# A change to a kernel

A Trainium2 kernel in Tile for eight cores. Each change is traced through the code before it is run; then its result is given, and at the end why.

## The inputs

From the reference program:

~~~python
kernel_name = 'mk_recurrent_d1_jaxref_r8_fd75f4'
~~~

The reference program's inputs, by name, type and shape, before any split over the cores:

~~~text
L0_attn_hidden: bfloat16 [2, 1024, 128]
L0_attn_norm1_w: bfloat16 [128]
L0_attn_norm2_w: bfloat16 [128]
L0_attn_g_wq: bfloat16 [128, 128]
L0_attn_g_kv_down: bfloat16 [128, 32]
L0_attn_g_k_up: bfloat16 [32, 32]
L0_attn_g_v_up: bfloat16 [32, 32]
L0_attn_g_wo: bfloat16 [128, 128]
L0_attn_l_wq: bfloat16 [128, 128]
L0_attn_l_wk: bfloat16 [128, 32]
L0_attn_l_wv: bfloat16 [128, 32]
L0_attn_l_wo: bfloat16 [128, 128]
L0_ffn_router_weight: bfloat16 [8, 128]
L0_ffn_router_bias: bfloat16 [8]
L0_ffn_gate_up_proj: bfloat16 [8, 512, 128]
L0_ffn_gate_up_proj_bias: bfloat16 [8, 512]
L0_ffn_down_proj: bfloat16 [8, 128, 256]
L0_ffn_down_proj_bias: bfloat16 [8, 128]
~~~

## The kernel

This version passes the check below.

~~~python
import numpy as np
import ml_dtypes
import concourse.bass as bass
from concourse import mybir
F32 = mybir.dt.float32
I32 = mybir.dt.int32
BF = mybir.dt.bfloat16
AF = mybir.ActivationFunctionType
ALU = mybir.AluOpType
AX = mybir.AxisListType
CORES = ("core_a", "core_b", "hbm")
G4 = ("core_b", "hbm")
GROUPS = [list(range(8))]
def input_shard_spec():
    return {
        "L0_attn_hidden": ("core_a", None, None),
        "L0_attn_g_wq": (None, G4),
        "L0_attn_g_k_up": (None, G4),
        "L0_attn_g_v_up": (None, G4),
        "L0_ffn_gate_up_proj": (CORES, None, None),
        "L0_ffn_gate_up_proj_bias": (CORES, None),
        "L0_ffn_down_proj": (CORES, None, None),
    }
def _rope_table(pos, base):
    inv = 1.0 / base ** (np.arange(0, 8, 2, dtype=np.float32) / np.float32(8))
    ang = pos[:, None].astype(np.float32) * inv[None, :].astype(np.float32)
    c, s = np.cos(ang), np.sin(ang)
    C = np.repeat(c, 2, axis=1)
    S = np.stack([-s, s], axis=-1).reshape(len(pos), 8)
    return np.stack([C, S], axis=1).astype(np.float32)
def _tables():
    g = _rope_table(np.arange(1024), 1000000.0).reshape(8, 128, 2, 8).transpose(1, 0, 2, 3)
    l = _rope_table(np.arange(288), 10000.0).reshape(3, 96, 2, 8).transpose(1, 0, 2, 3)
    cons = np.zeros((128, 176), np.float32)
    cons[:, :128] = g.reshape(128, 128)
    cons[:96, 128:] = l.reshape(96, 48)
    per = np.zeros((8, 128, 336), ml_dtypes.bfloat16)
    flags = np.zeros((8, 128, 8), np.float32)
    for c in range(8):
        b, j = divmod(c, 4)
        flags[c, :, 4 * b:4 * b + 4] = 1.0
        for kt, (q0, w) in enumerate(QW):
            kk = 96 * kt + np.arange(96)[:, None]
            qq = q0 + np.arange(w)[None, :]
            d = qq - kk
            m = (d >= 0) & (d < 32)
            if j == 0:
                m &= kk >= 32
            per[c, :96, QOFF[kt]:QOFF[kt] + w] = m
    per[:, :, 320:336] = flags.view(ml_dtypes.bfloat16)
    return cons, per
QW = ((32, 96), (96, 128), (192, 96))
QOFF = (0, 96, 224)
SCALE = float(1 / np.sqrt(8))
PMAX = float(7.0 * (1.0 + np.tanh(0.851 * 7.0)))
LATE = 5
def kernel(tc, ins, outs):
    nc = tc.nc
    cons_np, per_np = _tables()
    dr = dict(cons=nc.inline_tensor(cons_np, name="ropec"), per=nc.inline_tensor(per_np, name="percore"))
    with tc.sbuf_pool(name="sb", bufs=1) as sb, tc.sbuf_pool(name="wk", bufs=2) as wk, \
            tc.psum_pool(name="ps", bufs=1) as ps:
        aw = sb.tile([128, 8, 768], BF, name="aw")
        got = sb.tile([32, 8, 288], BF, name="got")
        ao = sb.tile([128, 2, 8, 128], BF, name="ao")
        with tc.manual_schedule():
            with tc.collective(replica_groups=GROUPS, shared_outs=[aw[:], got[:], ao[:, 0], ao[:, 1]], sems=4) as cc:
                _body(tc, nc, ins, outs[0], dr, sb, wk, ps, cc, aw, got, ao)
def _body(tc, nc, ins, out, dr, sb, wk, ps, cc, aw, got, ao):
    V, A, T, P = nc.vector, nc.scalar, nc.tensor, nc.gpsimd
    x = ins["L0_attn_hidden"][0]
    r_w, r_a, r_o0, r_o1 = cc.sems
    def S_(dt=F32, n=1024):
        return ps.tile([128, n], dt, name="s", tag="s", bufs=2)
    def F_(dt=F32, n=512):
        return ps.tile([128, n], dt, name="f", tag="f", bufs=3)
    def tl(shape, dt, name):
        return sb.tile(shape, dt, name=name)
    def fill(eng, ap, val):
        two = np.array([val, val], ml_dtypes.bfloat16).view(np.float32)[0]
        eng.memset(ap.bitcast(F32), float(two))
    xa = tl([128, 8, 128], BF, "xa")
    xr = x.rearrange("(t p) d -> p t d", p=128)
    n1 = tl([128, 1], BF, "n1")
    wg = tl([128, 64], BF, "wg")
    kvu = tl([32, 16], BF, "kvu")
    cons = tl([128, 176], F32, "cons")
    nc.sync.dma_start(out=xa[:, 0:4], in_=xr[:, 0:4])
    nc.scalar.dma_start(out=n1[:], in_=ins["L0_attn_norm1_w"][:].unsqueeze(1))
    nc.sync.dma_start(out=wg[:, 32:64], in_=ins["L0_attn_g_kv_down"][:, :])
    nc.scalar.dma_start(out=wg[:, 0:32], in_=ins["L0_attn_g_wq"][:, :])
    nc.sync.dma_start(out=kvu[:, 0:8], in_=ins["L0_attn_g_k_up"][:, :])
    nc.scalar.dma_start(out=kvu[:, 8:16], in_=ins["L0_attn_g_v_up"][:, :])
    nc.sync.dma_start(out=xa[:, 4:8], in_=xr[:, 4:8])
    nc.sync.dma_start(out=cons[:], in_=dr["cons"][:, :])
    tabg = cons[:, 0:128].rearrange("p (t c d) -> p t c d", t=8, c=2)
    tabl = cons[0:96, 128:176].rearrange("p (t c d) -> p t c d", t=3, c=2)
    we = tl([128, 4, 128], BF, "we")
    wd = tl([128, 256], BF, "wd")
    gub = tl([128, 4], BF, "gub")
    nc.sync.dma_start(out=we[:], in_=ins["L0_ffn_gate_up_proj"][0].rearrange("(c p) d -> p c d", p=128))
    nc.sync.dma_start(out=gub[:], in_=ins["L0_ffn_gate_up_proj_bias"][0].rearrange("(c p) -> p c", p=128))
    nc.sync.dma_start(out=wd[:], in_=ins["L0_ffn_down_proj"][0])
    pid = nc.sync.partition_id()
    j = pid % 4
    xf = tl([128, 2, 128], BF, "xf")
    nc.sync.dma_start(out=xf[:], in_=x[bass.ds(j * 256, 256), :].rearrange("(t p) d -> p t d", p=128))
    xh = tl([32, 128], BF, "xh")
    nc.sync.dma_start(out=xh[:], in_=x[bass.ds((j * 256 + 992) % 1024, 32), :])
    rw = tl([8, 128], BF, "rw")
    nc.sync.dma_start(out=rw[:], in_=ins["L0_ffn_router_weight"][:, :])
    rb = tl([1, 8], BF, "rb")
    nc.sync.dma_start(out=rb[:], in_=ins["L0_ffn_router_bias"][:].unsqueeze(0))
    db = tl([8, 128], BF, "db")
    nc.sync.dma_start(out=db[:], in_=ins["L0_ffn_down_proj_bias"][:, :])
    per = tl([128, 336], BF, "per")
    nc.sync.dma_start(out=per[:], in_=dr["per"][bass.ds(pid, 1)].rearrange("o p f -> p (o f)"))
    flg = per[0:32, 320:336].bitcast(F32)
    wo4 = tl([32, 4, 128], BF, "wo4")
    nc.sync.dma_start(out=wo4[:], in_=ins["L0_attn_g_wo"].rearrange("(g p) d -> p g d", p=32))
    n2 = tl([128, 1], BF, "n2")
    nc.sync.dma_start(out=n2[:], in_=ins["L0_attn_norm2_w"][:].unsqueeze(1))
    wl = tl([128, 192], BF, "wl")
    nc.sync.dma_start(out=wl[:, 0:128], in_=ins["L0_attn_l_wq"][:, :])
    nc.sync.dma_start(out=wl[:, 128:160], in_=ins["L0_attn_l_wk"][:, :])
    nc.sync.dma_start(out=wl[:, 160:192], in_=ins["L0_attn_l_wv"][:, :])
    wo2 = tl([128, 128], BF, "wo2")
    nc.sync.dma_start(out=wo2[:], in_=ins["L0_attn_l_wo"][:, :])
    onec = tl([128, 1], BF, "onec")
    V.memset(onec[:], 1.0)
    scr = tl([128, 2], F32, "scr")
    A.activation(scr[:, 0:1], onec[:], AF.Sqrt)
    wm = tl([128, 512], BF, "wm")
    fill(V, wm[:], 0.0)
    eye = tl([128, 128], BF, "eye")
    fill(P, eye[:], 0.0)
    P.affine_select(out=eye[:], in_=eye[:], compare_op=ALU.not_equal, fill=1.0, base=0,
                    pattern=[[-1, 128]], channel_multiplier=1)
    cen = tl([128, 128], BF, "cen")
    V.tensor_scalar(cen[:], eye[:], -1.0 / 128, None, op0=ALU.add)
    zq = tl([128, 8, 4, 32], BF, "zq")
    zk = tl([128, 8, 4, 32], BF, "zk")
    va = tl([128, 8, 16], BF, "va")
    fill(V, zq[:].rearrange("p t h d -> p (t h d)"), 0.0)
    fill(V, zk[:].rearrange("p t h d -> p (t h d)"), 0.0)
    fill(P, va[:].rearrange("p t d -> p (t d)"), 1.0)
    cm = tl([128, 128], BF, "cm")
    fill(P, cm[:], 0.0)
    P.affine_select(out=cm[:], in_=cm[:], compare_op=ALU.is_ge, fill=-30000.0, base=0,
                    pattern=[[1, 128]], channel_multiplier=-1)
    kz = tl([128, 4, 1024], BF, "kz")
    eyef = tl([128, 128], F32, "eyef")
    P.tensor_copy(eyef[:], eye[:])
    one = tl([1, 128], BF, "one")
    P.memset(one[:], 1.0)
    mine = tl([32, 8, 288], BF, "mine")
    P.memset(mine[:, :, 0:32], 0.0)
    w2 = tl([128, 352], BF, "w2")
    n2f = tl([128, 1], F32, "n2f")
    wo8 = tl([32, 8, 128], BF, "wo8")
    zl = tl([96, 3, 4, 4, 32], BF, "zl")
    zlk = tl([96, 3, 4, 32], BF, "zlk")
    vl = tl([96, 3, 4, 160], BF, "vl")
    ol = tl([96, 160], BF, "ol")
    vl40 = vl[:].rearrange("p t g (i s) -> p t g i s", s=40)
    ol40 = ol[:].rearrange("p (i s) -> p i s", s=40)
    fill(P, zl[:].rearrange("p t i g d -> p (t i g d)"), 0.0)
    fill(P, zlk[:].rearrange("p t g d -> p (t g d)"), 0.0)
    fill(P, ol[:], 0.0)
    P.memset(ol40[:, :, 0:8], 1.0)
    fill(P, vl[:].rearrange("p t g c -> p (t g c)"), 0.0)
    acc = ps.tile([128, 512], F32, name="acc")
    def warm(n, w=512):
        for _ in range(n):
            T.matmul(acc[:, 0:w], lhsT=wm[:, 0:128], rhs=wm[:, 0:w], start=True, stop=True)
    def newton(y, u, p, n):
        it = wk.tile([128, 64], I32, name="rs_i")[0:p, 0:n]
        t1 = wk.tile([128, 64], F32, name="rs_t")[0:p, 0:n]
        V.tensor_single_scalar(it, u.bitcast(I32), 1, op=ALU.arith_shift_right)
        yield
        V.tensor_scalar(it, it, -1.0, float(0x5F3759DF), op0=ALU.mult, op1=ALU.add)
        yield
        y0 = it.bitcast(F32)
        for k in range(2):
            V.tensor_tensor(t1, y0, y0, op=ALU.mult)
            yield
            V.scalar_tensor_tensor(t1, t1, -0.5, u, op0=ALU.mult, op1=ALU.mult)
            yield
            V.scalar_tensor_tensor(y, t1, 1.5, y0, op0=ALU.add, op1=ALU.mult)
            yield
            y0 = y
    warm(4)
    mn = tl([128, 128], BF, "mn")
    V.tensor_scalar(mn[:], cen[:], n1[:], None, op0=ALU.mult)
    pw = F_()
    T.matmul(pw[0:32, 64:192], lhsT=wg[:, 32:64], rhs=mn[:], start=True, stop=True)
    T.matmul(pw[:, 0:32], lhsT=mn[:], rhs=wg[:, 0:32], start=True, stop=True)
    kdT = tl([32, 128], BF, "kdT")
    A.copy(kdT[:], pw[0:32, 64:192])
    w1 = tl([128, 88], BF, "w1")
    xT = tl([128, 1024], BF, "xT")
    qT = tl([128, 1024], BF, "qT")
    kT = tl([128, 1024], BF, "kT")
    st = tl([128, 11, 6], F32, "st")
    mv = tl([128, 11, 2], F32, "mv")
    uu = tl([128, 8, 6], F32, "uu")
    t5 = tl([128, 8], F32, "t5")
    rr = tl([128, 8, 6], F32, "rr")
    uo = tl([128, 3], F32, "uo")
    ro = tl([128, 3], F32, "ro")
    nm = tl([128, 3], F32, "nm")
    P.memset(uo[:], 1.0)
    sq = tl([128, 8, 40], F32, "sq")
    ra = tl([128, 8, 40], F32, "ra")
    rb_ = tl([128, 8, 40], F32, "rb_")
    ms = tl([128, 8, 5], F32, "ms")
    H = (slice(0, 4), slice(4, 8))
    qk4 = lambda ap: ap.rearrange("p t (h d) -> p t h d", d=8)
    tb = lambda hf, c: tabg[:, H[hf], c].unsqueeze(2).to_broadcast([128, 4, 5, 8])
    def xt_front(hf):
        p = F_(BF, 1024)
        for t in range(4):
            T.transpose(p[:, t * 128:(t + 1) * 128], xa[:, 4 * hf + t], eye[:])
        return p
    def stats(hf):
        for t in range(4 * hf, 4 * hf + 4):
            V.bn_stats(st[:, t], xa[:, t])
        for t in range(4 * hf, 4 * hf + 4):
            V.bn_aggr(mv[:, t], st[:, t])
    ppv = [S_()[:, 0:512].rearrange("p (t c) -> p t c", t=4) for _ in range(2)]
    def proj(hf):
        for t in range(4):
            T.matmul(ppv[hf][:, t, 0:88], lhsT=xT[:, (4 * hf + t) * 128:(4 * hf + t + 1) * 128], rhs=w1[:],
                     start=True, stop=True)
        A.activation(sq[:, H[hf]], ppv[hf][:, :, 0:40], AF.Square)
    p0 = xt_front(0)
    A.copy(xT[:, 0:512], p0[:, 0:512])
    stats(0)
    T.matmul(pw[:, 32:48], lhsT=kdT[:], rhs=kvu[:], start=True, stop=True)
    sw_in = pw[:, 0:40].rearrange("p (c two) -> p c two", two=2)
    sw_out = w1[:, 40:80].rearrange("p (c two) -> p c two", two=2)
    V.tensor_copy(sw_out[:, :, 0], sw_in[:, :, 1])
    V.tensor_copy(sw_out[:, :, 1], sw_in[:, :, 0])
    V.tensor_copy(w1[:, 0:40], pw[:, 0:40])
    V.tensor_copy(w1[:, 80:88], pw[:, 40:48])
    proj(0)
    p1 = xt_front(1)
    A.copy(xT[:, 512:1024], p1[:, 0:512])
    stats(1)
    proj(1)
    wc = tl([128, 4, 128], BF, "wc")
    P.tensor_tensor(wc[:], we[:], we[:, :, 0:1].to_broadcast([128, 4, 128]), op=ALU.subtract)
    P.tensor_copy(wc[:, 0:2, 0:1], gub[:, 0:2].unsqueeze(2))
    P.tensor_scalar(wc[:, 2:4, 0:1], gub[:, 2:4].unsqueeze(2), 1.0, None, op0=ALU.add)
    fill(P, kz[:].rearrange("p h n -> p (h n)"), 0.0)
    mw = tl([128, 768], BF, "mw")
    pe = F_(BF, 1024)
    for c in range(2):
        T.transpose(pe[:, 512 + c * 128:512 + (c + 1) * 128], wd[:, c * 128:(c + 1) * 128], eye[:])
    for c in range(4):
        T.transpose(pe[:, c * 128:(c + 1) * 128], wc[:, c], eye[:])
    V.tensor_reduce(ms[:, H[0]], qk4(sq[:, H[0]]), axis=AX.X, op=ALU.add)
    V.tensor_tensor(qk4(ra[:, H[0]]), qk4(ppv[0][:, :, 0:40]), tb(0, 0), op=ALU.mult)
    V.tensor_scalar(uu[:, :, 5], mv[:, 0:8, 1], 1.0 + 1e-6, 1e-11, op0=ALU.mult, op1=ALU.add)
    V.tensor_reduce(ms[:, H[1]], qk4(sq[:, H[1]]), axis=AX.X, op=ALU.add)
    V.tensor_scalar(t5[:], uu[:, :, 5], 1e-6, None, op0=ALU.mult)
    V.tensor_tensor(qk4(rb_[:, H[0]]), qk4(ppv[0][:, :, 40:80]), tb(0, 1), op=ALU.mult)
    V.scalar_tensor_tensor(uu[:, :, 0:5], ms[:], 0.125, t5[:].unsqueeze(2).to_broadcast([128, 8, 5]),
                           op0=ALU.mult, op1=ALU.add)
    P.tensor_tensor(ra[:, H[0]], ra[:, H[0]], rb_[:, H[0]], op=ALU.add)
    A.activation(rr[:], uu[:], AF.Sqrt)
    A.activation(scr[:, 1:2], onec[:], AF.Exp)
    A.copy(mw[:], pe[:, 0:768])
    inc_w = cc.remote_dma_broadcast_einops(aw[:], mw[:], remote_sem=r_w, repeat="R p f -> S p R f")
    V.tensor_tensor(qk4(ra[:, H[1]]), qk4(ppv[1][:, :, 0:40]), tb(1, 0), op=ALU.mult)
    rf = rr[:].rearrange("p t c -> p (t c)")
    V.reciprocal(rf, rf)
    def norm_k(hf):
        V.tensor_tensor(zk[:, H[hf], :, 0:8], ra[:, H[hf], 32:40].unsqueeze(2).to_broadcast([128, 4, 4, 8]),
                        rr[:, H[hf], 4:5].unsqueeze(3).to_broadcast([128, 4, 4, 8]), op=ALU.mult)
    def norm_q(hf, eng=V):
        eng.tensor_tensor(zq[:, H[hf], :, 0:8], qk4(ra[:, H[hf]])[:, :, 0:4],
                          rr[:, H[hf], 0:4].unsqueeze(3).to_broadcast([128, 4, 4, 8]), op=ALU.mult)
    def norm_v(hf):
        V.tensor_tensor(va[:, H[hf], 0:8], ppv[hf][:, :, 80:88],
                        rr[:, H[hf], 5:6].to_broadcast([128, 4, 8]), op=ALU.mult)
    def turn(hf, z):
        pk = F_(BF, 1024)
        for t in range(4):
            T.transpose(pk[:, t * 128:(t + 1) * 128], z[:, 4 * hf + t].rearrange("p h d -> p (h d)"), eye[:])
        return pk
    norm_k(0)
    pk = turn(0, zk)
    norm_q(0)
    pq = turn(0, zq)
    A.copy(kT[:, 0:512], pk[:, 0:512])
    norm_v(0)
    for t in range(2):
        V.bn_stats(st[:, 8 + t], xf[:, t])
    V.bn_stats(st[0:32, 10], xh[:])
    V.tensor_copy(qT[:, 0:512], pq[:, 0:512])
    V.tensor_tensor(qk4(rb_[:, H[1]]), qk4(ppv[1][:, :, 40:80]), tb(1, 1), op=ALU.mult)
    norm_v(1)
    V.tensor_tensor(ra[:, H[1]], ra[:, H[1]], rb_[:, H[1]], op=ALU.add)
    norm_k(1)
    norm_q(1)
    xn = tl([128, 3, 128], F32, "xn")
    for t in range(2):
        V.bn_aggr(mv[:, 8 + t], st[:, 8 + t])
    V.bn_aggr(mv[0:32, 10], st[0:32, 10])
    V.tensor_scalar(uo[:, 0:2], mv[:, 8:10, 1], 1e-5, None, op0=ALU.add)
    V.tensor_scalar(uo[0:32, 2:3], mv[0:32, 10:11, 1], 1e-5, None, op0=ALU.add)
    for _ in newton(ro[:], uo[:], 128, 3):
        pass
    for t in range(2):
        V.tensor_scalar(xn[:, t], xf[:, t], mv[:, 8 + t, 0:1], ro[:, t:t + 1],
                        op0=ALU.subtract, op1=ALU.mult)
    V.tensor_scalar(xn[0:32, 2], xh[:], mv[0:32, 10, 0:1], ro[0:32, 2:3], op0=ALU.subtract, op1=ALU.mult)
    def prep1():
        pk, pq = turn(1, zk), turn(1, zq)
        yield
        V.tensor_copy(kT[:, 512:1024], pk[:, 0:512])
        V.tensor_copy(qT[:, 512:1024], pq[:, 0:512])
        for h in range(4):
            nc.sync.dma_start(out=kz[32 * h:32 * h + 32, h], in_=kT[32 * h:32 * h + 32, :])
        yield
    xnT = tl([128, 288], BF, "xnT")
    xnF = tl([128, 256], BF, "xnF")
    xnTf = tl([128, 288], F32, "xnTf")
    rwT = tl([128, 8], F32, "rwT")
    top = tl([128, 2, 8], F32, "top")
    cw = tl([128, 2, 8], F32, "cw")
    ew = tl([128, 2, 8], F32, "ew")
    nmx = tl([128, 2], F32, "nmx")
    ssum = tl([128, 2], F32, "ssum")
    cwh = tl([128, 2, 8], F32, "cwh")
    cwb = tl([128, 2, 8], BF, "cwb")
    cT = tl([8, 256], BF, "cT")
    y = tl([128, 2, 128], F32, "y")
    hT = tl([128, 8, 2, 256], BF, "hT")
    gg = tl([128, 2, 128], F32, "gg")
    def own():
        prw = F_(BF, 1024)
        T.transpose(prw[:, 0:8], rw[:], eye[0:8, 0:8])
        pxn = F_()
        T.transpose(pxn[:, 0:32], xn[0:32, 2], eyef[0:32, 0:32])
        for t in range(2):
            T.transpose(pxn[:, 32 + t * 128:160 + t * 128], xn[:, t], eyef[:])
        yield
        V.tensor_copy(rwT[:], prw[:, 0:8])
        V.tensor_copy(xnTf[:], pxn[:, 0:288])
        V.tensor_copy(xnF[:], xnTf[:, 32:288])
        P.memset(xnF[0:1, :], 1.0)
        P.tensor_copy(xnT[:], xnTf[:])
        yield
        plg = F_()
        for t in range(2):
            T.matmul(plg[:, t * 8:t * 8 + 8], lhsT=xnTf[:, 32 + t * 128:160 + t * 128], rhs=rwT[:],
                     start=True, stop=False)
            T.matmul(plg[:, t * 8:t * 8 + 8], lhsT=one[0:1, :], rhs=rb[:], start=False, stop=True)
        for t in range(2):
            V.max(top[:, t], plg[:, t * 8:t * 8 + 8])
        P.tensor_scalar(nmx[:], top[:, :, 0], -1.0, None, op0=ALU.mult)
        yield
        for t in range(2):
            A.activation(ew[:, t], plg[:, t * 8:t * 8 + 8], AF.Exp, bias=nmx[:, t:t + 1])
        yield
        for t in range(2):
            V.scalar_tensor_tensor(cw[:, t], plg[:, t * 8:t * 8 + 8], top[:, t, 3:4], ew[:, t],
                                   op0=ALU.is_ge, op1=ALU.mult)
        V.tensor_reduce(ssum[:], cw[:], axis=AX.X, op=ALU.add)
        V.reciprocal(ssum[:], ssum[:])
        V.tensor_tensor(cwb[:], cw[:], ssum[:].unsqueeze(2).to_broadcast([128, 2, 8]), op=ALU.mult)
        V.tensor_scalar(ssum[:], ssum[:], 0.5, None, op0=ALU.mult)
        V.tensor_tensor(cwh[:], cw[:], ssum[:].unsqueeze(2).to_broadcast([128, 2, 8]), op=ALU.mult)
        yield
        pct = F_(BF, 1024)
        for t in range(2):
            T.transpose(pct[0:8, t * 128:(t + 1) * 128], cwb[:, t], eye[:])
        V.tensor_copy(cT[:], pct[0:8, 0:256])
        yield
        py = F_()
        for t in range(2):
            T.matmul(py[:, t * 128:(t + 1) * 128], lhsT=cT[:, t * 128:(t + 1) * 128], rhs=db[:],
                     start=True, stop=True)
        V.tensor_copy(y[:], py[:, 0:256].rearrange("p (t d) -> p t d", t=2))
        yield
    def ffn():
        cc.wait_inc(r_w, inc_w, acquire=[aw[:]])
        pg, pu, po, th, uc, wide = {}, {}, {}, {}, {}, {}
        def st_a(e, dst, o):
            if e < LATE or e == 7:
                dst[e] = F_()
            else:
                if o == 256:
                    wide[e] = S_()
                dst[e] = wide[e][:, 2 * o:2 * o + 512]
            for c in range(2):
                T.matmul(dst[e][:, c * 256:(c + 1) * 256], lhsT=aw[:, e, o + c * 128:o + (c + 1) * 128],
                         rhs=xnF[:], start=True, stop=True)
        def st_b(e):
            th[e] = wk.tile([128, 512], BF, name="th")
            A.activation(th[e][:], pg[e][:], AF.Tanh, scale=0.851)
            uc[e] = wk.tile([128, 512], BF, name="uc")
            if e < LATE:
                V.tensor_scalar(uc[e][:], pu[e][:], 8.0, -6.0, op0=ALU.min, op1=ALU.max)
            else:
                A.copy(uc[e][:], pu[e][:])
                V.tensor_scalar(uc[e][:], uc[e][:], 8.0, -6.0, op0=ALU.min, op1=ALU.max)
        def st_c(e):
            g = wk.tile([128, 512], BF, name="gm")
            V.scalar_tensor_tensor(g[:], th[e][:], 1.0, pg[e][:], op0=ALU.add, op1=ALU.mult)
            V.tensor_scalar(g[:], g[:], PMAX, None, op0=ALU.min)
            (P if e < LATE else V).tensor_tensor(hT[:, e].rearrange("p c n -> p (c n)"), g[:], uc[e][:], op=ALU.mult)
        def st_d(e):
            po[e] = F_()
            for t in range(2):
                for c in range(2):
                    T.matmul(po[e][:, t * 128:(t + 1) * 128], lhsT=hT[:, e, c, t * 128:(t + 1) * 128],
                             rhs=aw[:, e, 512 + c * 128:512 + (c + 1) * 128], start=(c == 0), stop=(c == 1))
        def st_e(e):
            if e < LATE - 2:
                for t in range(2):
                    V.scalar_tensor_tensor(y[:, t], po[e][:, t * 128:(t + 1) * 128], cwh[:, t, e:e + 1], y[:, t],
                                           op0=ALU.mult, op1=ALU.add)
                return
            yt = wk.tile([128, 2, 128], F32, name="yt")
            for t in range(2):
                A.activation(yt[:, t], po[e][:, t * 128:(t + 1) * 128], AF.Copy, scale=cwh[:, t, e:e + 1])
            P.tensor_tensor(y[:], y[:], yt[:], op=ALU.add)
        for e in range(LATE):
            st_a(e, pu, 256)
            if e > 1:
                st_e(e - 2)
            yield
            st_a(e, pg, 0)
            yield
            st_b(e)
            if e > 0:
                st_d(e - 1)
            yield
            st_c(e)
            yield
        yield "late"
        for e in (LATE, LATE + 1):
            st_a(e, pu, 256)
            st_a(e, pg, 0)
        for k in range(LATE, 10):
            if k < 8:
                st_b(k)
            st_e(k - 2)
            if k < 8:
                st_c(k)
            if k == LATE + 1:
                st_a(7, pu, 256)
                st_a(7, pg, 0)
            if k < 9:
                st_d(k - 1)
            yield
        thy = tl([128, 2, 128], F32, "thy")
        A.activation(thy[:], y[:], AF.Tanh, scale=0.5)
        V.scalar_tensor_tensor(gg[:], thy[:], 1.0, y[:], op0=ALU.add, op1=ALU.mult)
        P.tensor_scalar(gg[:], gg[:], 0.5, None, op0=ALU.mult)
    def local_weights():
        P.tensor_copy(n2f[:], n2[:])
        P.tensor_scalar(w2[:, 0:160], wl[:, 0:160], n2f[:], None, op0=ALU.mult)
        P.tensor_scalar(w2[:, 320:352], wl[:, 160:192], n2f[:], None, op0=ALU.mult)
        w2i = w2[:, 0:160].rearrange("p (c two) -> p c two", two=2)
        w2s = w2[:, 160:320].rearrange("p (c two) -> p c two", two=2)
        yield
        P.tensor_copy(w2s[:, :, 0], w2i[:, :, 1])
        P.tensor_copy(w2s[:, :, 1], w2i[:, :, 0])
        yield
        for b in range(2):
            P.tensor_tensor(wo8[:, 4 * b:4 * b + 4], wo4[:],
                            flg[:, 4 * b:4 * b + 4].unsqueeze(2).to_broadcast([32, 4, 128]), op=ALU.mult)
            yield
    accv = acc[:, 0:288].rearrange("p (q h c) -> p q h c", q=8, h=4)
    att = tl([128, 8, 4, 8], BF, "att")
    rden = tl([128, 8, 4], F32, "rden")
    def score(qc, kb, hp):
        off = max(0, kb * 128 - qc * 512)
        w = 512 - off
        qs = qc * 512 + off
        sc = S_()
        scv = sc[:].rearrange("p (h c) -> p h c", h=2)
        diag = kb >= 4 * qc
        for i in range(2):
            h = 2 * hp + i
            rows = slice(32 * h, 32 * h + 32) if qc == 0 else slice(0, 128)
            kk = kT if qc == 0 else kz[:, h]
            T.matmul(scv[:, i, 0:w], lhsT=kk[rows, kb * 128:(kb + 1) * 128], rhs=qT[rows, qs:qs + w],
                     start=True, stop=not diag)
        if diag:
            for i in range(2):
                T.matmul(scv[:, i, 0:128], lhsT=eye[:], rhs=cm[:], start=False, stop=True)
        pt = wk.tile([128, 2, 512], BF, name="pt", bufs=5)
        A.activation(pt[:, :, 0:w], scv[:, :, 0:w], AF.Exp, scale=SCALE)
        return off, w, pt
    def close(jj):
        qs = slice(2 * jj, 2 * jj + 2)
        V.reciprocal(rden[:, qs], accv[:, qs, :, 8])
        V.tensor_tensor(att[:, qs], accv[:, qs, :, 0:8], rden[:, qs].unsqueeze(3).to_broadcast([128, 2, 4, 8]),
                        op=ALU.mult)
        yield
        pt = F_(BF, 1024)
        for t in range(2):
            T.transpose(pt[0:32, t * 128:(t + 1) * 128], att[:, 2 * jj + t].rearrange("p h d -> p (h d)"), eye[:])
        yield
        V.tensor_copy(mine[:, jj, 32:288], pt[0:32, 0:256])
        if jj < 3:
            V.tensor_copy(mine[:, jj + 1, 0:32], pt[0:32, 224:256])
        P.tensor_copy(mine[:, 4 + jj, 32:288], mine[:, jj, 32:288])
        if jj < 3:
            P.tensor_copy(mine[:, jj + 5, 0:32], mine[:, jj + 1, 0:32])
        yield
    g_p1, g_own, g_ffn, g_lw = prep1(), own(), ffn(), local_weights()
    steps = [(qc, kb, hp) for qc in range(2) for kb in range(4 * qc + 4) for hp in range(2)]
    plan = {0: [g_p1], 1: [g_p1], 2: [], 3: [g_own], 4: [g_own], 5: [g_own, g_lw]}
    for si in range(6, 24):
        plan[si] = [g_own, g_ffn, g_lw] if si < 10 else [g_own, g_ffn]
    done = {}
    nxt = 0
    late = False
    for si, (qc, kb, hp) in enumerate(steps):
        while nxt < len(steps) and nxt <= si + 2:
            done[nxt] = score(*steps[nxt])
            nxt += 1
        off, w, pt = done.pop(si)
        for i in range(2):
            h = 2 * hp + i
            for q in reversed(range(off // 128, 4)):
                qt = 4 * qc + q
                T.matmul(accv[:, qt, h], lhsT=pt[:, i, q * 128 - off:(q + 1) * 128 - off], rhs=va[:, kb, 0:9],
                         start=(si == 0 and i == 0 and q == 3), stop=(kb == qt), skip_group_check=True)
        for g in plan[si]:
            if g is g_ffn:
                if not late:
                    late = next(g) == "late"
            else:
                next(g, None)
        if hp == 1 and kb >= 4 * qc and kb % 2 == 1:
            g = close(kb // 2)
            for d in range(1, 4):
                plan.setdefault(si + d, []).insert(0, g)
    for si in range(24, 27):
        for g in plan.get(si, []):
            next(g, None)
    inc_a = cc.remote_dma_broadcast_einops(got[:], mine[:], remote_sem=r_a, rearrange="R p S f -> S p R f")
    for _ in g_lw:
        pass
    while not late:
        late = next(g_ffn) == "late"
    next(g_ffn)
    px = F_()
    T.matmul(px[:, 0:288], lhsT=eye[:], rhs=xnT[:], start=True, stop=False)
    cc.wait_inc(r_a, inc_a, acquire=[got[:]])
    for r in range(8):
        T.matmul(px[:, 0:288], lhsT=wo8[:, r], rhs=got[:, r], start=False, stop=(r == 7))
    x1T = tl([128, 288], BF, "x1T")
    V.tensor_copy(x1T[:], px[:, 0:288])
    x1q = tl([128, 288], BF, "x1q")
    V.tensor_tensor(x1q[:], x1T[:], x1T[:], op=ALU.mult)
    next(g_ffn)
    pa, pb = S_(), S_()
    pl = [pa[0:96, 0:512], pa[0:96, 512:1024], pb[0:96, 0:512]]
    for t in range(3):
        T.matmul(pl[t][:, 0:352], lhsT=x1T[:, t * 96:(t + 1) * 96], rhs=w2[:], start=True, stop=True)
    for t in range(3):
        T.matmul(pl[t][:, 352:353], lhsT=x1q[:, t * 96:(t + 1) * 96], rhs=onec[:], start=True, stop=True)
    sql = tl([96, 3, 160], F32, "sql")
    rl = tl([96, 3, 160], F32, "rl")
    rl2 = tl([96, 3, 160], F32, "rl2")
    ul = tl([96, 3, 21], F32, "ul")
    rrl = tl([96, 3, 21], F32, "rrl")
    msl = tl([96, 3, 20], F32, "msl")
    tl1 = tl([96, 3, 1], F32, "tl1")
    pv2 = pa[0:96].rearrange("p (t c) -> p t c", t=2)
    parts = ((slice(0, 2), pv2), (slice(2, 3), pb[0:96, 0:512].unsqueeze(1)))
    h8 = lambda ap: ap.rearrange("p t (h d) -> p t h d", d=8)
    for ts, pv in parts:
        A.activation(sql[:, ts], pv[:, :, 0:160], AF.Square)
    rope = []
    for ts, pv in parts:
        nt = ts.stop - ts.start
        tb = lambda c, ts=ts, nt=nt: tabl[:, ts, c].unsqueeze(2).to_broadcast([96, nt, 20, 8])
        rope.append(lambda ts=ts, pv=pv, tb=tb: V.tensor_tensor(h8(rl[:, ts]), h8(pv[:, :, 0:160]), tb(0), op=ALU.mult))
        rope.append(lambda ts=ts, pv=pv, tb=tb: V.tensor_tensor(h8(rl2[:, ts]), h8(pv[:, :, 160:320]), tb(1), op=ALU.mult))
    rope.append(lambda: V.tensor_tensor(rl[:], rl[:], rl2[:], op=ALU.add))
    for ts, pv in parts:
        V.tensor_scalar(ul[:, ts, 20:21], pv[:, :, 352:353], 1.0 / 128, 1e-6, op0=ALU.mult, op1=ALU.add)
    rope[0]()
    V.tensor_scalar(tl1[:], ul[:, :, 20:21], 1e-6, None, op0=ALU.mult)
    V.tensor_reduce(msl[:], h8(sql[:]), axis=AX.X, op=ALU.add)
    next(g_ffn)
    V.scalar_tensor_tensor(ul[:, :, 0:20], msl[:], 0.125, tl1[:].to_broadcast([96, 3, 20]),
                           op0=ALU.mult, op1=ALU.add)
    fill_in = rope[1:]
    for _ in newton(rrl[:].rearrange("p t c -> p (t c)"), ul[:].rearrange("p t c -> p (t c)"), 96, 63):
        if fill_in:
            fill_in.pop(0)()
    next(g_ffn)
    V.tensor_tensor(zlk[:, :, :, 0:8], rl[:, :, 128:160].rearrange("p t (g d) -> p t g d", g=4),
                    rrl[:, :, 16:20].unsqueeze(3).to_broadcast([96, 3, 4, 8]), op=ALU.mult)
    pk = F_(BF, 1024)
    for t in range(3):
        T.transpose(pk[:, t * 96:(t + 1) * 96], zlk[:, t].rearrange("p g d -> p (g d)"), eye[0:96, 0:96])
    klT = tl([128, 288], BF, "klT")
    A.copy(klT[:], pk[:, 0:288])
    for t in range(3):
        V.tensor_tensor(zl[:, t, :, :, 0:8].rearrange("p i g d -> p g i d"),
                        rl[:, t, 0:128].rearrange("p (g i d) -> p g i d", g=4, i=4),
                        rrl[:, t, 0:16].rearrange("p (g i) -> p g i", g=4).unsqueeze(3)
                        .to_broadcast([96, 4, 4, 8]), op=ALU.mult)
    pq = [F_(BF, 1024), F_(BF, 1024)]
    qlT = tl([128, 4, 288], BF, "qlT")
    for t in range(3):
        for i in range(4):
            o = (i % 2) * 288 + t * 96
            T.transpose(pq[i // 2][:, o:o + 96], zl[:, t, i].rearrange("p g d -> p (g d)"), eye[0:96, 0:96])
    vln = tl([96, 3, 32], BF, "vln")
    A.copy(qlT[:, 2:4].rearrange("p i n -> p (i n)"), pq[1][:, 0:576])
    V.tensor_copy(qlT[:, 0:2].rearrange("p i n -> p (i n)"), pq[0][:, 0:576])
    for t in range(3):
        V.tensor_scalar(vln[:, t], pl[t][:, 320:352], rrl[:, t, 20:21], None, op0=ALU.mult)
    P.tensor_copy(vl40[:, :, :, :, 0:8],
                  vln[:].rearrange("p t (g d) -> p t g d", g=4).unsqueeze(3).to_broadcast([96, 3, 4, 4, 8]))
    num, den = acc, F_()
    lsteps = [(kt, gh) for kt in range(3) for gh in range(2)]
    def lscore(kt, gh):
        q0, w = QW[kt]
        sc = S_()
        scv = sc[0:96].rearrange("p (g i c) -> p g i c", g=2, i=4)
        for i in range(4):
            for g2 in range(2):
                g = gh * 2 + g2
                T.matmul(scv[:, g2, i, 0:w], lhsT=klT[32 * g:32 * g + 32, kt * 96:(kt + 1) * 96],
                         rhs=qlT[32 * g:32 * g + 32, i, q0:q0 + w], start=True, stop=True)
        pt = wk.tile([96, 2, 4, 128], BF, name="ptl", bufs=5)
        A.activation(pt[:, :, :, 0:w], scv[:, :, :, 0:w], AF.Exp, scale=SCALE)
        mb = per[0:96, QOFF[kt]:QOFF[kt] + w].unsqueeze(1).unsqueeze(1).to_broadcast([96, 2, 4, w])
        V.tensor_tensor(pt[:, :, :, 0:w], pt[:, :, :, 0:w], mb, op=ALU.mult)
        return pt
    rdl = tl([128, 256], F32, "rdl")
    o2 = tl([128, 256], BF, "o2")
    fin = tl([128, 2, 128], F32, "fin")
    mo = tl([128, 2, 128], BF, "mo")
    incs = [None, None]
    def pv(kt, both):
        q0, w = QW[kt]
        for i in range(4):
            first = kt == 0 and i == 0
            last = kt == 2 and i == 3
            for dst, wt in ((num, lambda g: vl[:, kt, g, 32 * i:32 * i + 32]), (den, lambda g: ol[:, 32 * i:32 * i + 32])):
                for g in range(4):
                    T.matmul(dst[32 * g:32 * g + 32, q0 - 32:q0 - 32 + w], lhsT=wt(g),
                             rhs=both[g // 2][:, g % 2, i, 0:w], start=first, stop=last, skip_group_check=True)
    def divide(lo, hi):
        V.reciprocal(rdl[:, lo:hi], den[:, lo:hi])
        V.tensor_tensor(o2[:, lo:hi], num[:, lo:hi], rdl[:, lo:hi], op=ALU.mult)
    def finish(t, sem):
        pf = F_()
        T.matmul(pf[:, 0:128], lhsT=x1T[:, 32 + t * 128:160 + t * 128], rhs=eye[:], start=True, stop=False)
        T.matmul(pf[:, 0:128], lhsT=o2[:, t * 128:(t + 1) * 128], rhs=wo2[:], start=False, stop=True)
        V.tensor_tensor(fin[:, t], pf[:, 0:128], gg[:, t], op=ALU.mult)
        V.tensor_tensor(mo[:, t], fin[:, t], xf[:, t], op=ALU.add)
        incs[t] = cc.remote_dma_broadcast_einops(ao[:, t], mo[:, t], remote_sem=sem, repeat="R p f -> S p R f")
    a0, a1 = lscore(0, 0), lscore(0, 1)
    b0, b1 = lscore(1, 0), lscore(1, 1)
    for _ in g_ffn:
        pass
    pv(0, (a0, a1))
    c0, c1 = lscore(2, 0), lscore(2, 1)
    pv(1, (b0, b1))
    divide(0, 128)
    finish(0, r_o0)
    pv(2, (c0, c1))
    divide(128, 256)
    finish(1, r_o1)
    for t, sem in ((0, r_o0), (1, r_o1)):
        cc.wait_inc(sem, incs[t], acquire=[ao[:, t]])
        for b in range(2):
            (nc.sync if b == 0 else nc.scalar).dma_start(
                out=out[b].rearrange("(j t p) d -> p t j d", j=4, t=2)[:, t], in_=ao[:, t, 4 * b:4 * b + 4])
~~~

## The check

Each version is built for the chip and then run in the instruction-level simulator with its race detector on. The run must end, and the outputs must be finite and agree with the reference within bounds. A version can fail by a data race, a semaphore race, a deadlock, NaN or inf, wrong values, a read of memory that it has not written, or a refusal by the build. The simulator fills memory that was never written with NaN and refuses most reads of bytes that still belong to an earlier tile. Tile gives a tile its slot at its first write; tiles of one tag take their slots in the order in which the code first writes them, while other ready work may be reordered; a deadlock over slots is found when the kernel is built.

## Change 1, to the kernel above

~~~diff
--- before.py
+++ after.py
@@ -54,6 +54,8 @@
 SCALE = float(1 / np.sqrt(8))
 PMAX = float(7.0 * (1.0 + np.tanh(0.851 * 7.0)))
 LATE = 5
+BOUND_G = 16.0
+BOUND_L = 16.0
 def kernel(tc, ins, outs):
     nc = tc.nc
     cons_np, per_np = _tables()
@@ -275,6 +277,17 @@
     V.tensor_tensor(qk4(ra[:, H[1]]), qk4(ppv[1][:, :, 0:40]), tb(1, 0), op=ALU.mult)
     rf = rr[:].rearrange("p t c -> p (t c)")
     V.reciprocal(rf, rf)
+    okg = tl([128, 8, 5], F32, "okg")
+    okb = tl([128, 40], BF, "okb")
+    flag = tl([1, 2], F32, "flag")
+    flagi = tl([1, 2], I32, "flagi")
+    P.tensor_tensor(okg[:], rr[:, :, 0:5], rr[:, :, 0:5], op=ALU.mult)
+    P.tensor_tensor(okg[:], okg[:], ms[:], op=ALU.mult)
+    def count(ok, p, n, k):
+        pc = F_()
+        T.matmul(pc[0:1, 0:n], lhsT=onec[0:p], rhs=ok, start=True, stop=True)
+        V.tensor_reduce(flag[:, k:k + 1], pc[0:1, 0:n], axis=AX.X, op=ALU.add)
+        V.tensor_copy(flagi[:, k:k + 1], flag[:, k:k + 1])
     def norm_k(hf):
         V.tensor_tensor(zk[:, H[hf], :, 0:8], ra[:, H[hf], 32:40].unsqueeze(2).to_broadcast([128, 4, 4, 8]),
                         rr[:, H[hf], 4:5].unsqueeze(3).to_broadcast([128, 4, 4, 8]), op=ALU.mult)
@@ -360,6 +373,7 @@
             T.matmul(plg[:, t * 8:t * 8 + 8], lhsT=one[0:1, :], rhs=rb[:], start=False, stop=True)
         for t in range(2):
             V.max(top[:, t], plg[:, t * 8:t * 8 + 8])
+        V.tensor_single_scalar(okb[:], okg[:].rearrange("p t c -> p (t c)"), BOUND_G, op=ALU.is_le)
         P.tensor_scalar(nmx[:], top[:, :, 0], -1.0, None, op0=ALU.mult)
         yield
         for t in range(2):
@@ -384,6 +398,7 @@
             T.matmul(py[:, t * 128:(t + 1) * 128], lhsT=cT[:, t * 128:(t + 1) * 128], rhs=db[:],
                      start=True, stop=True)
         V.tensor_copy(y[:], py[:, 0:256].rearrange("p (t d) -> p t d", t=2))
+        count(okb[:], 128, 40, 0)
         yield
     def ffn():
         cc.wait_inc(r_w, inc_w, acquire=[aw[:]])
@@ -546,6 +561,9 @@
     for si in range(24, 27):
         for g in plan.get(si, []):
             next(g, None)
+    fg = nc.values_load(flagi[0:1, 0:1], min_val=0, max_val=128 * 40)
+    with tc.If(fg < 128 * 40):
+        _safe_global(V, A, T, S_, F_, tl, wk, acc, accv, qT, kT, va, cm, eye, close)
     inc_a = cc.remote_dma_broadcast_einops(got[:], mine[:], remote_sem=r_a, rearrange="R p S f -> S p R f")
     for _ in g_lw:
         pass
@@ -682,3 +700,33 @@
         for b in range(2):
             (nc.sync if b == 0 else nc.scalar).dma_start(
                 out=out[b].rearrange("(j t p) d -> p t j d", j=4, t=2)[:, t], in_=ao[:, t, 4 * b:4 * b + 4])
+def _safe_global(V, A, T, S_, F_, tl, wk, acc, accv, qT, kT, va, cm, eye, close):
+    mx = tl([128, 1], F32, "sg_mx")
+    first = True
+    for t in range(8):
+        nk = (t + 1) * 128
+        for h in range(4):
+            rows = slice(32 * h, 32 * h + 32)
+            sc = S_()
+            for c in range(0, nk, 512):
+                w = min(512, nk - c)
+                last = c + w == nk
+                T.matmul(sc[:, c:c + w], lhsT=qT[rows, t * 128:(t + 1) * 128], rhs=kT[rows, c:c + w],
+                         start=True, stop=not last)
+            T.matmul(sc[:, nk - 128:nk], lhsT=cm[:], rhs=eye[:], start=False, stop=True)
+            V.reduce_max(mx[:], sc[:, 0:nk], axis=AX.X)
+            V.tensor_scalar(mx[:], mx[:], -SCALE, None, op0=ALU.mult)
+            pr = wk.tile([128, 1024], BF, name="sg_p", bufs=1)
+            A.activation(pr[:, 0:nk], sc[:, 0:nk], AF.Exp, bias=mx[:], scale=SCALE)
+            pT = F_(BF, 1024)
+            for kb in range(t + 1):
+                T.transpose(pT[:, kb * 128:(kb + 1) * 128], pr[:, kb * 128:(kb + 1) * 128], eye[:])
+            ps = wk.tile([128, 1024], BF, name="sg_t", bufs=1)
+            V.tensor_copy(ps[:, 0:nk], pT[:, 0:nk])
+            for kb in range(t + 1):
+                T.matmul(accv[:, t, h], lhsT=ps[:, kb * 128:(kb + 1) * 128], rhs=va[:, kb, 0:9],
+                         start=first, stop=(kb == t), skip_group_check=True)
+                first = False
+    for jj in range(4):
+        for _ in close(jj):
+            pass
~~~

### Trace

1. Hunks in order.
 - Two constants, `BOUND_G` and `BOUND_L`, both 16.0; `BOUND_L` is read nowhere in the printed lines.
 - New SBUF tiles `okg` [128,8,5] F32, `okb` [128,40] BF, `flag` [1,2] F32 and `flagi` [1,2] I32; two gpsimd multiplies; a helper `count` that takes one `f` tile.
 - In `own`, third segment: `okb` is written on vector.
 - In `own`, last segment: `count(okb[:], 128, 40, 0)`.
 - After the attention loop: `values_load` of `flagi[0:1, 0:1]`, and `tc.If(fg < 128 * 40)` around `_safe_global`.
 - `_safe_global` itself: tags `s` and `f`, new `sg_mx`, `sg_p`, `sg_t`, the bank `acc`, and `close`, which writes `att`, `rden` and `mine`.

2. The gpsimd multiplies. `P.tensor_tensor(okg[:], rr[:, :, 0:5], rr[:, :, 0:5], ...)` follows `V.reciprocal(rf, rf)`, which fills all of `rr`. The second reads `ms`, whose halves `H[0]` and `H[1]` come from the two `V.tensor_reduce` lines. No later line writes `rr` or `ms` (the local part uses `rrl` and `msl`). Every operand is SBUF, so the Trainium skill's rule that GpSimd cannot touch PSUM is kept. The two multiplies run back to back with a read-after-write on `okg`, but every partition stays with its own Q7 core, so the skill's stale cross-core case does not arise. Could gpsimd block vector in a circle? `rr` needs `uu` from vector and the scalar Sqrt, and neither waits on a later gpsimd instruction. No cycle here.

3. The flag's value. `rr` holds 1/sqrt(u) with u = 0.125·ms + t5, where t5 > 0. So `okg` = ms/(0.125·ms + t5), which lies below 8 for every ms ≥ 0. Rounding cannot lift it to 16, so `is_le` writes 1.0 in all 128×40 places. The matmul with `onec[0:128]` ([128,1], ones) gives 128 in each of 40 columns; the reduce gives 5120, exact in fp32, and the copy to I32 gives 5120. `fg < 5120` is false on each core. The branch is not taken at run time, though it must still build.

4. `okb` and legality of `count`. `okb` is written in the third segment of `own` (si 5) and read in the seventh (si 9). Both matmul operands are BF over 128 partitions, and the output is 40 fp32 columns at partition 0 of one bank with `start=True`. Vector reads one PSUM operand and writes SBUF. `flag[:, 1:2]` stays unwritten; does anything read it? Only column 0 is copied and only `flagi[0:1, 0:1]` is loaded. No unwritten byte is read.

5. Slots of `f` at si 9 (three banks). `own` runs at si 3 to 9, `ffn` from si 6. `close(1)` is made at si 7 and runs at 8, 9 and 10, at the front of each list. At si 9, before `count`: `pg[0]` is live until `st_c(0)` later in si 9; the `pt` of `close(1)` was just written and is read at si 10; `py` takes the third slot. `pc` then needs `py`'s slot. `V.tensor_copy(y[:], py...)` stands before `count` and depends on nothing later. The slot frees, `pc` is written, vector reads it, and `st_c(0)` comes after on vector. The question is whether slots rotate strictly: order `pu0, pg0, pct, pt, py` under a ring would put `py` on `pg0`'s bank while `pg0`'s reader follows `y`'s copy on vector, a deadlock in the version that passes. So slots come from the free pool, as the language's slot allocation says, and `pc` fits.

6. Slots of `f` at the If. `ffn` is advanced at si 6 to 23, 18 times; each early expert takes 4, so 18 = 4·4 + 2. Expert 4 has done `st_a(pu)` and `st_a(pg)` but not `st_b`: two slots live. `po[2]` was read by `st_e(2)` in the first of these; `po[3]` is not yet written. `close(3)` ran at 24 to 26, so its `pt` is read. One slot is free at the If.
 Inside, each (t, h) writes one `pT`, which vector copies into `ps`; the next `pT` reuses that slot. Each `close(jj)` also takes one and reads it before the next. One slot suffices, and nothing inside waits on `st_b(4)`, which lies after the block.

7. Slots of `s`. `wide[5]` is made only after the "late" yield, past the If, and all 24 score tiles were read by Exp. Both slots are free; `sc` is written, masked, reduced and exponentiated in turn. No conflict.

8. The branch body by hand, since the builder sees it.
 - t=0, h=0: nk=128, one matmul [128,128] with `stop=False`, then the mask, which gives out[q,k] = cm[k,q], masked where q < k, the right orientation.
 - t=3: nk=512, mask on 384:512 in bank 0.
 - t=4: c=0 fills bank 0 and stops; c=512 is 128 wide in bank 1, mask on 512:640.
 - t=7, h=3: c=0 and c=512, mask on 896:1024; eight transposes fill 1024 BF columns, exactly one bank.

 No matmul crosses a bank. `rows` is 32h on both operands. `mx` is an F32 [128,1] bias.
 The first accumulation uses `start=True`, clearing the bits of `acc`'s bank; the other groups find clear bits and overwrite, on disjoint columns, as the skill's zero region permits. All of `accv` was already read by `close(0)` to `close(3)` before the block.
 `close(jj)` is a fresh generator and writes `mine` whole; the sends come after.

9. Names. The signature has V, A, T, S_, F_, tl, wk, acc, accv, qT, kT, va, cm, eye and close, and the call passes the same fifteen in order. `SCALE`, `F32`, `BF`, `AX`, `AF` and `ALU` are module names. The local `ps` shadows nothing used there. `sg_p` and `sg_t` add 4 KiB per partition, small growth.

10. Ordering around the block. Could `values_load` read `flagi` early? It is a tracked read of a tile vector wrote at si 9, and Tile makes the semaphores. Could the send of `mine` miss a write when the branch is skipped? The writes of `close(3)` precede the If, and the language says the block is scheduled as a unit with Tile making every semaphore. How the builder balances semaphores for a skipped block under `tc.manual_schedule()` and `tc.collective` is not printed; the printed lines show no broken order. The send of `mine` and its wait stand outside the `tc.If`, so remote counts `inc_a` still match.

11. Weighing. No printed line yields a race, a slot cycle, an unwritten read or a wrong number. The riskiest new access is `pT` in the If while `pu[4]` and `pg[4]` hold two of three `f` banks; `V.tensor_copy(ps[:, 0:nk], pT[:, 0:nk])` closes it by freeing the third bank each round. The remaining doubt is the If inside a manual schedule, as a build refusal or a deadlock. The forecast is a pass, with the branch skipped on every core.

Verdict before the run: it passes the check (chance of passing: 66 in 100).

### Result

The version deadlocked.

~~~text
concourse.bass_interp.DeadlockException: Deadlock detected!
Tile f_864 (needed by I-855, BassTileConditionalBlock from kernel.py::565) is waiting for a slot of tag 'f' (without tag= or offset=, a tile's tag is its name) of pool 'ps' (bufs=3); only 2 of that tag's slots are held (by f_824, f_831), but this control-flow block can't start until as many are free as its body uses.
If the tiles on a line above must be live at the same time, raise bufs= for their tag or give some of them another tag.
Core 0, ins I-1515, InstRemoteDMABroadcastHostgenTriggerAnt from kernel.py::567 deadlocked waiting for instruction I-1498, InstTensorCopy from kernel.py::530 to complete in instruction I-1515
Core 0, ins I-1515, InstRemoteDMABroadcastHostgenTriggerAnt from kernel.py::567 deadlocked waiting for instruction I-1495, InstTensorCopy from kernel.py::525 to complete in instruction I-1515
Core 0, ins I-1515, InstRemoteDMABroadcastHostgenTriggerAnt from kernel.py::567 deadlocked waiting for instruction I-1514, InstTensorCopy from kernel.py::528 to complete in instruction I-1515
Core 0, ins I-1515, InstRemoteDMABroadcastHostgenTriggerAnt from kernel.py::567 deadlocked waiting for instruction I-1489, InstTensorCopy from kernel.py::530 to complete in instruction I-1515
Core 0, ins I-1515, InstRemoteDMABroadcastHostgenTriggerAnt from kernel.py::567 deadlocked waiting for instruction I-1486, InstTensorCopy from kernel.py::525 to complete in instruction I-1515
Core 0, ins I-1515, InstRemoteDMABroadcastHostgenTriggerAnt from kernel.py::567 deadlocked waiting for instruction I-1505, InstTensorCopy from kernel.py::527 to complete in instruction I-1515
Core 0, ins I-1515, InstRemoteDMABroadcastHostgenTriggerAnt from kernel.py::567 deadlocked waiting for instruction I-1496, InstTensorCopy from kernel.py::527 to complete in instruction I-1515
Core 0, ins I-1515, InstRemoteDMABroadcastHostgenTriggerAnt from kernel.py::567 deadlocked waiting for instruction
~~~

## Trying a fix

The message's first lines name tag `f` (bufs=3): the conditional block at line 565 waits although only two slots, f_824 and f_831, are held, because it starts only when as many are free as its body uses. The recount gives 18 steps of `ffn` before the If, four per expert, so `pu[4]` and `pg[4]` are likely those two. Their readers in `st_b(4)` and `st_c(4)` come after the block. The body writes 32 `pT` tiles and four `pt` tiles through `F_`, so it likely claims more than the one free slot. The sends waiting on copies in `close` are consequences; the list is cut. The change's If set this off. The body needs slots idle at the If. All eight banks are allotted, but both `s` slots are idle, so `pT` and `close`'s `pt` there belong under `s`.

~~~diff
--- before.py
+++ after.py
@@ -513,5 +513,5 @@
         A.activation(pt[:, :, 0:w], scv[:, :, 0:w], AF.Exp, scale=SCALE)
         return off, w, pt
-    def close(jj):
+    def close(jj, alloc=F_):
         qs = slice(2 * jj, 2 * jj + 2)
         V.reciprocal(rden[:, qs], accv[:, qs, :, 8])
@@ -519,5 +519,5 @@
                         op=ALU.mult)
         yield
-        pt = F_(BF, 1024)
+        pt = alloc(BF, 1024)
         for t in range(2):
             T.transpose(pt[0:32, t * 128:(t + 1) * 128], att[:, 2 * jj + t].rearrange("p h d -> p (h d)"), eye[:])
@@ -719,5 +719,5 @@
             pr = wk.tile([128, 1024], BF, name="sg_p", bufs=1)
             A.activation(pr[:, 0:nk], sc[:, 0:nk], AF.Exp, bias=mx[:], scale=SCALE)
-            pT = F_(BF, 1024)
+            pT = S_(BF, 1024)
             for kb in range(t + 1):
                 T.transpose(pT[:, kb * 128:(kb + 1) * 128], pr[:, kb * 128:(kb + 1) * 128], eye[:])
@@ -729,4 +729,4 @@
                 first = False
     for jj in range(4):
-        for _ in close(jj):
+        for _ in close(jj, S_):
             pass
~~~

The body now takes no `f` slot, so `pu[4]` and `pg[4]` may stay live. It uses at most two `s` slots; all 24 score tiles are read by then and `wide` starts later. Each `sc` ends at Exp and each `pT` at its copy, so the body cannot starve itself. A [128,1024] BF tile fits a two-bank slot, and PSUM remains at eight banks. The doubt left is a later fault of the If within the manual schedule. Chance of passing: 80 in 100.

The patched version passed the check.

The run confirms that the kernel builds and passes with the body's tiles under `s`. It does not test the move of `pT` or that of `close`'s `pt` alone and, since 5120 skips the branch, none of `_safe_global`'s arithmetic; the patched version was not run on a chip. The patch cures the fault for the check. It gives up the separate slots that `sc` had from `pT` and from `close`'s `pt`. For "The sends waiting on copies", the printed lines name one send, `I-1515`.

## Why change 1 failed

A control-flow block takes its slots as a whole: per the message, as many must be free at its start as its body uses. The holders' readers stand behind the block, in `while not late`, so under `tc.manual_schedule()` neither side can go first. Before the change there was no such block here: the lines around it were straight-line code, where each `f` tile waited only for its own slot.

On a chip. The build stops while the instructions are being ordered, so no program exists and nothing reaches a chip.

The trace in hindsight. Step 6 found the place and counted it rightly: two `f` slots live, one free. It then went wrong with "One slot suffices", reasoning as for straight-line code, where slots are granted tile by tile. Step 10 itself recalled that the block "is scheduled as a unit", but this was never applied to slots.

Step 6's remark that nothing inside waits on `st_b(4)` is true of the instructions, but the block as a whole waits for it.

Step 11 repeated the error in "No printed line yields" a slot cycle, and by closing its riskiest access with the copy out of `pT`. It left a deadlock only as a general doubt about a manual schedule. Step 7's count for `s` is right, and the patched version rests on it. Step 3's untaken branch gives no shelter, because slots are assigned at build. Step 8's remark that `close(jj)` "writes `mine` whole" is false but harmless: columns 0:32 of entries 0 and 4 are never written by `close` and keep the zeros of the memset.

To carry over. When a `tc.If` is inserted into a manually ordered kernel, list for each pool tag the tiles first written before it whose last use comes after it. Per the message, the slots its body uses for tiles first written in it must be free at its start, even if reuse inside would need only one and even if the branch is never taken.
